# Attention phase rescheduled: row-maxima lookahead, unrolled ScalarE loops, split query gather and reordered per-head VectorE and TensorE work

A Trainium2 kernel in raw Bass, reviewed for correctness before it was run.

## The reference

~~~python
import numpy as np
import jax
import jax.numpy as jnp
def _softmax(x, axis=-1):
    return jax.nn.softmax(x, axis=axis)
def _gelu(x):
    return jax.nn.gelu(x, approximate=True)
def _silu(x):
    return jax.nn.silu(x)
def _sigmoid(x):
    return jax.nn.sigmoid(x)
def _layernorm(x, axis=-1, eps=1e-05):
    m = jnp.mean(x, axis=axis, keepdims=True)
    v = jnp.var(x, axis=axis, keepdims=True)
    return (x - m) / jnp.sqrt(v + eps)
def _scatter_add(tgt, idx, src, axis=0):
    return tgt.at[idx].add(src)
def _segment_sum(src, seg, n):
    return jax.ops.segment_sum(src, seg, n)
kernel_name = 'mk_adaln_d1_jaxref_r4_e992a8'
def setup_inputs(seed: int=0):
    np.random.seed(seed)
    _w = jnp.asarray
    def _L0_attn_setup():
        import jax, jax.numpy as jnp
        import numpy as np
        B, L, D = (2, 512, 256)
        H = 16
        DH = D // H
        FACTOR = 0.6
        U = max(1, min(L, int(FACTOR * L)))
        def _split_heads(x):
            b, l, d = x.shape
            return x.reshape(b, l, H, DH).transpose(0, 2, 1, 3)
        key = jax.random.key(seed)
        ks = jax.random.split(key, 9)
        s = 0.02
        return {'x': jax.random.normal(ks[0], (B, L, D), dtype=jnp.float32), 'Wq': jax.random.normal(ks[1], (D, D), dtype=jnp.float32) * s, 'bq': jnp.zeros((D,), dtype=jnp.float32), 'Wk': jax.random.normal(ks[2], (D, D), dtype=jnp.float32) * s, 'bk': jnp.zeros((D,), dtype=jnp.float32), 'Wv': jax.random.normal(ks[3], (D, D), dtype=jnp.float32) * s, 'bv': jnp.zeros((D,), dtype=jnp.float32), 'Wo': jax.random.normal(ks[4], (D, D), dtype=jnp.float32) * s, 'bo': jnp.zeros((D,), dtype=jnp.float32)}
    _L0_attn_in = _L0_attn_setup()
    def _L0_ffn_setup():
        import jax, jax.numpy as jnp
        import numpy as np
        B, SEQ, DIM = (2, 1024, 256)
        E, S = (8, 128)
        HID = 4 * DIM
        SCALE = DIM ** 0.5
        def rmsnorm(x, gamma):
            n = jnp.linalg.norm(x, axis=-1, keepdims=True)
            return x / jnp.maximum(n, 1e-12) * SCALE * gamma
        key = jax.random.key(seed)
        ks = jax.random.split(key, 4)
        w_init = lambda k, shape: jax.random.normal(k, shape, dtype=jnp.float32) * 0.02
        return {'x': jax.random.normal(ks[0], (B, SEQ, DIM), dtype=jnp.float32), 'norm_gamma': jnp.ones((DIM,), jnp.float32), 'slot_norm_gamma': jnp.ones((DIM,), jnp.float32), 'slot_embeds': jax.random.normal(ks[1], (E, S, DIM), dtype=jnp.float32), 'w1': w_init(ks[2], (E, DIM, HID)), 'b1': jnp.zeros((E, HID), jnp.float32), 'w2': w_init(ks[3], (E, HID, DIM)), 'b2': jnp.zeros((E, DIM), jnp.float32)}
    _L0_ffn_in = _L0_ffn_setup()
    _L0_c = _w((lambda *s: np.random.randn(*s).astype(np.float32) * 0.05)(2, 256))
    _L0_wmod = _w((lambda *s: np.random.randn(*s).astype(np.float32) * 0.05)(256, 6 * 256) * 256 ** (-0.5))
    _d = {'L0_attn_x': _L0_attn_in['x'], 'L0_attn_Wq': _L0_attn_in['Wq'], 'L0_attn_bq': _L0_attn_in['bq'], 'L0_attn_Wk': _L0_attn_in['Wk'], 'L0_attn_bk': _L0_attn_in['bk'], 'L0_attn_Wv': _L0_attn_in['Wv'], 'L0_attn_bv': _L0_attn_in['bv'], 'L0_attn_Wo': _L0_attn_in['Wo'], 'L0_attn_bo': _L0_attn_in['bo'], 'L0_ffn_norm_gamma': _L0_ffn_in['norm_gamma'], 'L0_ffn_slot_norm_gamma': _L0_ffn_in['slot_norm_gamma'], 'L0_ffn_slot_embeds': _L0_ffn_in['slot_embeds'], 'L0_ffn_w1': _L0_ffn_in['w1'], 'L0_ffn_b1': _L0_ffn_in['b1'], 'L0_ffn_w2': _L0_ffn_in['w2'], 'L0_ffn_b2': _L0_ffn_in['b2'], 'L0_c': _L0_c, 'L0_wmod': _L0_wmod}
    _x0 = _d['L0_attn_x']
    _d['L0_attn_x'] = jax.random.normal(jax.random.fold_in(jax.random.key(seed), 1), (2, 2048, 256), dtype=_x0.dtype)
    del _x0
    return _d
def reference(L0_attn_x, L0_attn_Wq, L0_attn_bq, L0_attn_Wk, L0_attn_bk, L0_attn_Wv, L0_attn_bv, L0_attn_Wo, L0_attn_bo, L0_ffn_norm_gamma, L0_ffn_slot_norm_gamma, L0_ffn_slot_embeds, L0_ffn_w1, L0_ffn_b1, L0_ffn_w2, L0_ffn_b2, L0_c, L0_wmod):
    def _L0_attn_ref(x, Wq, bq, Wk, bk, Wv, bv, Wo, bo):
        import jax, jax.numpy as jnp
        import numpy as np
        B, L, D = (2, 512, 256)
        H = 16
        DH = D // H
        FACTOR = 0.6
        U = max(1, min(L, int(FACTOR * L)))
        def _split_heads(x):
            b, l, d = x.shape
            return x.reshape(b, l, H, DH).transpose(0, 2, 1, 3)
        b, l, _ = x.shape
        scale = 1.0 / jnp.sqrt(jnp.asarray(DH, dtype=x.dtype))
        q = _split_heads(x @ Wq + bq)
        k = _split_heads(x @ Wk + bk)
        v = _split_heads(x @ Wv + bv)
        scores = jnp.einsum('bhqd,bhkd->bhqk', q, k) * scale
        sparsity = scores.max(axis=-1) - scores.mean(axis=-1)
        _, top_idx = jax.lax.top_k(sparsity, U)
        q_sel = jnp.take_along_axis(q, top_idx[..., None], axis=2)
        scores_sel = jnp.einsum('bhud,bhkd->bhuk', q_sel, k) * scale
        attn = jax.nn.softmax(scores_sel, axis=-1)
        out_sel = jnp.einsum('bhuk,bhkd->bhud', attn, v)
        bi = jnp.arange(b)[:, None, None]
        hi = jnp.arange(H)[None, :, None]
        out = jnp.zeros_like(q).at[bi, hi, top_idx].set(out_sel)
        out = out.transpose(0, 2, 1, 3).reshape(b, l, D)
        return out @ Wo + bo
    def _L0_ffn_ref(x, norm_gamma, slot_norm_gamma, slot_embeds, w1, b1, w2, b2):
        import jax, jax.numpy as jnp
        import numpy as np
        B, SEQ, DIM = (2, 1024, 256)
        E, S = (8, 128)
        HID = 4 * DIM
        SCALE = DIM ** 0.5
        def rmsnorm(x, gamma):
            n = jnp.linalg.norm(x, axis=-1, keepdims=True)
            return x / jnp.maximum(n, 1e-12) * SCALE * gamma
        xn = rmsnorm(x, norm_gamma)
        sn = rmsnorm(slot_embeds, slot_norm_gamma)
        logits = jnp.einsum('bnd,esd->bnes', xn, sn)
        dispatch = jax.nn.softmax(logits, axis=1)
        b, n, e, s = logits.shape
        combine = jax.nn.softmax(logits.reshape(b, n, e * s), axis=-1)
        slots = jnp.einsum('bnd,bnes->besd', xn, dispatch)
        h = jnp.einsum('besd,edh->besh', slots, w1) + b1[None, :, None, :]
        h = jax.nn.gelu(h, approximate=False)
        eo = jnp.einsum('besh,ehd->besd', h, w2) + b2[None, :, None, :]
        eo = eo.reshape(b, e * s, DIM)
        out = jnp.einsum('bmd,bnm->bnd', eo, combine)
        return out
    x = L0_attn_x
    mod = (_silu(L0_c) @ L0_wmod).reshape(L0_c.shape[0], 6, 1, -1)
    sa, ca, ga, sb, cb, gb = (mod[:, 0], mod[:, 1], mod[:, 2], mod[:, 3], mod[:, 4], mod[:, 5])
    ga = (2 * (ga >= 0) - 1) * jnp.maximum(jnp.abs(ga), 0.25)
    gb = (2 * (gb >= 0) - 1) * jnp.maximum(jnp.abs(gb), 0.25)
    h = _layernorm(x, axis=-1) * (1 + ca) + sa
    x = x + ga * _L0_attn_ref(h, L0_attn_Wq, L0_attn_bq, L0_attn_Wk, L0_attn_bk, L0_attn_Wv, L0_attn_bv, L0_attn_Wo, L0_attn_bo)
    h = _layernorm(x, axis=-1) * (1 + cb) + sb
    x = x + gb * _L0_ffn_ref(h, L0_ffn_norm_gamma, L0_ffn_slot_norm_gamma, L0_ffn_slot_embeds, L0_ffn_w1, L0_ffn_b1, L0_ffn_w2, L0_ffn_b2)
    return x
_drawn_inputs = setup_inputs
def setup_inputs(seed=0):
    import zlib
    import numpy as np
    out = dict(_drawn_inputs(seed))
    spreads = {'L0_attn_bq': (0.0, 0.8),
     'L0_attn_bk': (0.0, 0.8),
     'L0_attn_bv': (0.0, 0.8),
     'L0_attn_bo': (0.0, 0.329),
     'L0_ffn_norm_gamma': (1.0, 0.6),
     'L0_ffn_slot_norm_gamma': (1.0, 0.6),
     'L0_ffn_b1': (0.0, 0.8),
     'L0_ffn_b2': (0.0, 0.341)}
    factors = {'L0_attn_Wq': 8.0, 'L0_attn_Wk': 8.0, 'L0_attn_Wv': 8.0, 'L0_attn_Wo': 8.0}
    for name, (base, spread) in spreads.items():
        noise = np.random.default_rng([zlib.crc32(name.encode()), seed]).standard_normal(out[name].shape)
        drawn = base * np.exp(spread * noise) if base else spread * noise
        out[name] = jnp.asarray(drawn.astype(out[name].dtype))
    for name, factor in factors.items():
        out[name] = (out[name] * factor).astype(out[name].dtype)
    return out
~~~

## The kernel before

This version passed the check below.

Parts that the change does not touch are left out, as marked.

~~~python
from contextlib import ExitStack
import concourse.bass as bass
from concourse import mybir
F32 = mybir.dt.float32
BF16 = mybir.dt.bfloat16
FP16 = mybir.dt.float16
I32 = mybir.dt.int32
U32 = mybir.dt.uint32
ALU = mybir.AluOpType
ACT = mybir.ActivationFunctionType
AX = mybir.AxisListType
P = 128
LN_EPS = 1e-5
GATE_MIN = 0.25
NORM_MIN = 1e-12
class Count:
    def __init__(self, base=0):
        self.base, self.n = base, 0
    def next(self):
        self.n += 1
        return self.base + self.n
class Area:
# ... lines 23 to 45 left out
def adaln_block(nc, x, Wq, bq, Wk, bk, Wv, bv, Wo, bo, gamma, slot_gamma, slot_embeds,
                w1, b1, w2, b2, c, wmod, out):
    B, L, D = x.shape
    E, S, _ = slot_embeds.shape
    HID = w1.shape[2]
    H = 16
    DH = D // H
    U = int(0.6 * 512)
    M = E * S
    NT = L // P
    DC = D // P
    HC = HID // P
    SCALE = 1.0 / DH ** 0.5
    RMS = D ** 0.5
    HALF = L // 2
    G = 4
    GW = G * P
    NG = NT // G
    TERMS = 6 * DH
    UP = U + 1
    CH = (U + P - 1) // P
    PAIRS = H // 2
    ROUNDS = 16
    KBAR = HALF
    K1 = KBAR + 8
    K2 = K1 + HALF
    KW = K2 + HALF
    assert (B, L, D, S, HID, NT * H) == (2, 2048, 256, P, 1024, 256) and UP % 2 == 0
    q_parts = [nc.dram_tensor(f"q_parts{b}", [3, D, L], BF16).ap() for b in range(B)]
    k_parts = [nc.dram_tensor(f"k_parts{b}", [3, D, KW], BF16).ap() for b in range(B)]
    heads_out = [nc.dram_tensor(f"heads_out{b}", [L * H, DH], F32).ap() for b in range(B)]
    mod_dram = nc.dram_tensor("mod_rows", [B, 6 * D], F32).ap()
    with ExitStack() as ctx:
        def sb(name, shape, dt=F32):
            return ctx.enter_context(nc.sbuf_tensor(name, shape, dt))
        def sem(name):
            return ctx.enter_context(nc.semaphore(name))
        PS = ctx.enter_context(nc.psum_tensor("psum", [P, 8, 512], F32))
        X = sb("x_res", [P, B, NT, D])
# ... lines 85 to 92 left out
        SNT = sb("slots_T", [P, DC, M])
# ... lines 94 to 112 left out
        NM = sb("negmax_parts", [P, NT, H, 3], BF16)
        XN1 = sb("xn", [P, NT, D + 1])
        XN = XN1[:, :, 0:D]
# ... lines 116 to 118 left out
        V = a.take([NT, H, DH + 1])
        QN = a.take([NT, 3, D], BF16)
        OH = a.take([2, NT, UP], BF16)
        LS = Area(big).take([NT, M])
# ... lines 123 to 135 left out
        XH = a.take([2, G, D])
        hT = a.take([2, DC, GW])
        SPL = a.take([5, 3, GW], BF16)
        R1 = a.take([2, GW])
        KF = a.take([DC, GW])
        KD = a.take([GW])
        QF = a.take([2, 2, D])
        HB = a.take([DC, NG])
# ... lines 144 to 147 left out
        KS = [a.take([2056], BF16) for _ in range(2)]
        QS1 = [a.take([L], BF16) for _ in range(2)]
        SC = a.take([4, HALF])
        SMX = a.take([H, NT])
        SMN = a.take([H, NT])
        a = Area(work)
        K2S = [a.take([L], BF16) for _ in range(2)]
        SK = a.take([2, NT, TERMS + 6], BF16)
        QS = a.take([2, UP], BF16)
        stage_c = a.at
        PX = a.take([4, 2, UP])
        Vh = a.take([2, NT, 32])
        OS = a.take([CH * P])
        OR = a.take([CH, DH + 1])
        ORr = a.take([CH])
        ON = a.take([2, CH, DH])
        IDX = a.take([2, CH], U32)
# ... lines 165 to 171 left out
        MK = a.take([2, NT * H], BF16)
# ... lines 173 to 175 left out
        AO = a.take([4, D])
        AT = a.take([2, D])
        XS = a.take([2, D])
        XT = a.take([2, DC, P])
# ... lines 180 to 182 left out
        SL = a.take([D])
        SLT = a.take([DC, P])
        EB = a.take([D])
# ... lines 186 to 188 left out
        MXR = a.take([M])
        HBs = a.take([HC, P])
        CM = a.take([M])
# ... lines 192 to 194 left out
        Y = a.take([2, D])
        EO = sb("expert_out", [P, E, D])
# ... lines 197 to 252 left out
        def _(sp):
            for k in range(B):
                sp.dma_start(cT[:, :, k], c[k].rearrange("(c p) -> p c", p=P), allow_slow_non_contiguous=True).then_inc(cond_in, 16)
            sp.dma_start(wmods, wmod.rearrange("(c p) n -> p c n", p=P)).then_inc(cond_in, 16)
            sp.dma_start(X[:, 0], x_v[0]).then_inc(x_in[0], 16)
# ... lines 258 to 260 left out
            for dst, src in ((bqc, bq), (bkc, bk)):
                sp.dma_start(dst[:], src.rearrange("(c p) -> p c", p=P), allow_slow_non_contiguous=True).then_inc(params_in, 16)
            for dst, src in ((bqB[:], bq), (bvB[:], bv), (boB[:], bo), (gamB[:], gamma), (slotG, slot_gamma)):
                sp.dma_start(dst, rowv(src)).then_inc(params_in, 16)
            sp.dma_start(b1s[:], b1.rearrange("e (j p) -> p e j", p=P), allow_slow_non_contiguous=True).then_inc(params_in, 16)
            sp.wait_ge(mod_done, 1)
            sp.dma_start(mod_dram, modrow[0:B, :]).then_inc(mod_out, 16)
            sp.wait_ge(mod_out, 16)
            for k in range(2):
                for b in range(B):
                    sp.dma_start(modC[:, k, :, b], mod_dram[b, k * D:(k + 1) * D].rearrange("(c p) -> p c", p=P),
                                 allow_slow_non_contiguous=True).then_inc(mod_in, 16)
            for b in range(B):
                sp.dma_start(modR[:, b].rearrange("p k d -> p (k d)"),
# ... lines 275 to 282 left out
            for b in range(B):
# ... lines 284 to 297 left out
                sp.dma_start(k_parts[b][:, :, KBAR:K1].rearrange("r (c p) n -> p c r n", p=P)[:, 0], kbp[:, 0],
                             allow_slow_non_contiguous=True).then_inc(kbar_out, 16)
                sp.dma_start(k_parts[b][:, :, KBAR:K1].rearrange("r (c p) n -> p c r n", p=P)[:, 1], kbp[:, 1],
                             allow_slow_non_contiguous=True).then_inc(kbar_out, 16)
                for k in range(5):
                    sp.wait_ge(parts_out[k], 16 * 4 * (b + 1))
                sp.wait_ge(kbar_out, 32 * (b + 1))
                sp.wait_ge(hT_used, 2 + 4 * (b + 1))
                with sp.Fori(0, PAIRS) as i:
                    for par in range(2):
# ... lines 308 to 310 left out
                        for n in (3, 2, 1):
                            sp.dma_start(KS[par][at:at + n * DH, 0:K1 + HALF], k_parts[b][0:n, bass.ds(h0, DH), 0:K1 + HALF]).then_inc(kq_in[par], 16)
                            at += n * DH
                        at = 0
                        for r, n in ((0, 3), (1, 2), (2, 1)):
                            for k in range(n):
                                sp.dma_start(QS1[par][at:at + DH, :], q_parts[b][r, bass.ds(h0, DH), :]).then_inc(kq_in[par], 16)
                                at += DH
                sp.wait_ge(pads_ready, 3 * (b + 1))
                with sp.Fori(0, PAIRS) as i:
                    for par in range(2):
# ... lines 322 to 324 left out
                        for n in (3, 2, 1):
                            sp.dma_start(K2S[par][at:at + n * DH, :], k_parts[b][0:n, bass.ds(h0, DH), K1:KW]).then_inc(k2_in[par], 16)
                            at += n * DH
                for k in range(2):
                    sp.wait_ge(scattered[k], (b + 1) * PAIRS * CH * 16)
                sp.wait_ge(k2_used, (b + 1) * H + 2)
                with sp.Fori(0, NT // 4) as i:
# ... lines 332 to 334 left out
                with sp.Fori(0, E) as e:
# ... lines 336 to 339 left out
                    sp.wait_ge(eo_done, b * E + e)
                    sp.dma_start(B2, b2[bass.ds(e, 1), :].to_broadcast([P, D])).then_inc(w2_in, 16)
                with sp.Fori(0, NT // 2) as i:
                    for par in range(2):
# ... lines 344 to 349 left out
        def _(pool):
# ... lines 351 to 372 left out
            for b in range(B):
                K = 8 + 2 + 4
# ... lines 375 to 412 left out
                NMv = NM[:].rearrange("p t h r -> p (t h) r")
                pool.wait_ge(max_done, (b + 1) * H * NT + 4)
                g.tensor_copy(NMv[:, :, 0], nm).then_inc(pstep, 1)
                pool.wait_ge(pstep, ps.next())
# ... lines 417 to 428 left out
                pool.wait_ge(pads_ready, 3 * (b + 1))
                def build(i, par, n):
                    h = i * 2 + n
                    if n > 1 or b:
                        pool.wait_ge(p_used, b * 64 + i * 8 + ((n - 1) * 4 + 2))
                    pool.sem_inc(pool_held, 1)
                    g.tensor_copy(Vh[:, par, :, 0:DH + 1], V[:, :, bass.ds(h, 1)].rearrange("p t o r -> p t (o r)")).then_inc(vh_ready, 1)
                def scatter(i, par, n):
                    pool.wait_ge(on_ready, b * H + i * 2 + (n + 1))
# ... lines 438 to 470 left out
        def _(act):
# ... lines 472 to 480 left out
            for k in range(4):
                act.wait_ge(snT_ready, k + 1)
                s.activation(SNT[:, k // 2, (k % 2) * 512:(k % 2) * 512 + 512], PS[:, 4 + k], ACT.Identity).then_inc(snT_done, 1)
            for b in range(B):
                if b == 0:
# ... lines 486 to 493 left out
                def take_tokens(g):
                    for cc in range(DC):
                        act.wait_ge(xT_ready, b * 8 + g * 2 + cc + 1)
                        if cc == 0:
                            act.wait_ge(hT_used, b * 4 + g + 1)
                        s.activation(hT[:, g % 2, cc], PS[:, cc], ACT.Identity, bias=modC[:, 0, cc, b:b + 1],
                                     scale=modC[:, 1, cc, b:b + 1], accum_out=HB[:, cc, g:g + 1]).then_inc(hT_ready, 1)
                take_tokens(0)
                for g in range(NG):
                    m = 10 * (g // 2) + 4 * (g % 2)
                    for side in range(2):
                        for cc in range(DC):
                            u = g * 4 + side * 2 + cc
                            act.wait_ge(qk_ready, b * 16 + u + 1)
                            act.wait_ge(parts_out[m % 5], b * 64 + 16 * (m // 5))
                            s.activation(SPL[:, m % 5, 0], PS[:, 2 + u % 2], ACT.Identity,
                                         bias=(bqc, bkc)[side][:, cc:cc + 1]).then_inc(part1_ready, 1)
                            m += 2 if side and g % 2 else 1
                    if g < NG - 1:
                        take_tokens(g + 1)
                for k in range(5):
                    act.wait_ge(parts_out[k], 64 * (b + 1))
                with act.Fori(0, PAIRS) as i:
                    n = 0
                    for par in range(2):
                        for t in range(NT + 1):
                            act.wait_ge(diff_ready, b * (H * 17) + i * 34 + (n + 1))
                            if t < NT:
                                act.wait_ge(max_done, b * (H * NT) + i * 32 + (par * NT + t + 1))
                                s.activation(SC[:, t % 4], PS[:, 2 * (n % 2):2 * (n % 2) + 2].rearrange("p a n -> p (a n)"), ACT.Relu).then_inc(relu_done, 1)
                            else:
                                s.activation(SMN[:, bass.ds(i * 2 + par, 1)].rearrange("p o t -> p (o t)"), PS[:, 2 * (n % 2), 0:NT], ACT.Identity).then_inc(relu_done, 1)
                            n += 1
                def take_queries(i, par, n):
                    act.wait_ge(gathered, b * H + i * 2 + (n + 3))
                    s.activation(QS[0:TERMS + 5, par, 0:U], PS[0:TERMS + 5, 4, 0:U], ACT.Identity).then_inc(qs_ready, 1)
                def exps(i, par, gs):
                    for k in gs:
                        v = i * 16 + (par * 8 + k)
                        act.wait_ge(s_ready, b * 128 + v + 1)
                        act.wait_ge(p_used, b * 64 + i * 8 + (par * 4 + k // 2 + 1))
                        slot = k % 4
                        s.activation(PX[:, slot, :, 0:U], PS[:, 2 * (k % 2):2 * (k % 2) + 2, 0:U], ACT.Exp, scale=SCALE).then_inc(p_ready, 1)
                take_queries(0, 0, 0)
                def act_head(i, par, more):
                    exps(i, par, range(0, 7))
                    if more:
                        take_queries(i, 1 - par, par + 1)
                    exps(i, par, range(7, 8))
                with act.Fori(0, PAIRS - 1) as i:
                    for par in range(2):
                        act_head(i, par, True)
                act_head(PAIRS - 1, 0, True)
                act_head(PAIRS - 1, 1, False)
                act.wait_ge(oT_used, H * (b + 1))
                with act.Fori(0, NT // 2) as i:
                    for par in range(2):
                        act.wait_ge(aoT_ready, b * NT + i * 2 + (par + 5))
                        s.activation(AT[:, par], PS[:, par, 0:D], ACT.Identity).then_inc(at_ready, 1)
                act.wait_ge(var_ready, 3 + 3 * b)
                s.activation(rs_y[:], rs_v[:], ACT.Sqrt).then_inc(sqrt_done, 1)
                with act.Fori(0, NT) as t:
                    act.wait_ge(h2_ready, b * NT + t + 1)
                    act.wait_ge(ss_ready, b * NT + t + 1)
                    s.activation(sq, row(XN, t), ACT.Square, accum_out=ss[:, bass.ds(t, 1)]).then_inc(ss_ready, 1)
                act.wait_ge(var_ready, 4 + 3 * b)
                s.activation(rs_y[:], rs_v[:], ACT.Sqrt).then_inc(sqrt_done, 1)
                def turned(i, par, n):
                    act.wait_ge(xsT_ready, b * NT + i * 2 + (n + 1))
                    s.activation(XT[:, par], PS[:, par, 0:D].rearrange("p (c n) -> p c n", c=DC), ACT.Identity).then_inc(xt_ready, 1)
                def keep_logits(i, par):
                    act.wait_ge(lg_ready, b * NT + i * 2 + (par + 1))
                    s.activation(row(LS, i * 2 + par), PS[:, 2 + 2 * par:4 + 2 * par].rearrange("p a n -> p (a n)"), ACT.Identity).then_inc(lg_copied, 1)
                turned(0, 0, 0)
                with act.Fori(0, NT // 2 - 1) as i:
# ... lines 569 to 574 left out
                for k in range(2):
                    act.wait_ge(mxb_ready, 2 * b + k + 1)
                    s.activation(MXR[:, k * 512:(k + 1) * 512], PS[:, 6 + k], ACT.Identity).then_inc(mxr_ready, 1)
                def dispatch(e, n):
                    act.wait_ge(shift0_ready, b * E + e + (n + 1))
# ... lines 580 to 593 left out
                def combine_exp(i, par, n):
                    t = i * 2 + n
                    s.activation(E2[:, par], LS[:, t] if isinstance(t, int) else row(LS, t), ACT.Exp, bias=nrm[:, bass.ds(t, 1)],
                                 accum_out=z2[:, bass.ds(t, 1)]).then_inc(e2_ready, 1)
                def combine_turned(i, par):
                    act.wait_ge(e2x_ready, b * NT + i * 2 + (par + 1))
                    act.wait_ge(y_ready, b * NT + i * 2 + (par + 1))
                    s.activation(E2T[:, par].rearrange("p e n -> p (e n)"), PS[:, 2 * par:2 * par + 2].rearrange("p a n -> p (a n)"), ACT.Identity).then_inc(e2T_ready, 1)
                act.wait_ge(eo_ready, (b + 1) * E)
                act.wait_ge(eo_done, (b + 1) * E)
# ... lines 604 to 612 left out
        def _(dve):
# ... lines 614 to 680 left out
            for b in range(B):
# ... lines 682 to 784 left out
                def row_maximum(i, par, t):
                    n = par * NT + t
                    dve.wait_ge(base_ready, b * (H * NT) + i * 32 + (n + 1 + 2 * NT))
                    dve.wait_ge(relu_done, b * (H * 17) + i * 34 + (n + par + 3))
                    dve.sem_inc(vector_held, 1)
                    v.tensor_tensor_reduce(SC[:, t % 4], PS[:, 4 + 2 * (t % 2):6 + 2 * (t % 2)].rearrange("p a n -> p (a n)"), SC[:, t % 4], 1.0, -3.0e38,
                                           ALU.add, ALU.max, SMX[:, i * 2 + par, t:t + 1]).then_inc(max_done, 1)
                for h in range(H):
                    for t in range(NT):
                        row_maximum(h // 2, h % 2, t)
                dve.wait_ge(relu_done, (b + 1) * (H * 17) + 2)
                dve.wait_ge(max_done, (b + 1) * (H * NT) + 4)
                v.tensor_scalar(negmax[:].rearrange("p t h -> p h t"), SMX, -1.0, None, ALU.mult)
                v.tensor_tensor(spars[:].rearrange("p t h -> p h t"), SMX, SMN, ALU.subtract).then_inc(vstep, 1)
                dve.wait_ge(vstep, vs.next())
                spf = spars[:].rearrange("p t h -> p (t h)")
# ... lines 801 to 847 left out
                dve.wait_ge(rank_ready, b + 1)
                def onehot(i, par, n):
                    dve.wait_ge(gathered, b * H + i * 2 + (n + 1))
                    h = i * 2 + n
                    for t in range(NT):
                        last = v.tensor_scalar(OH[:, par, t], iota[:], rank[:, t, bass.ds(h, 1)], None, ALU.is_equal)
                    last.then_inc(oh_ready, 1)
                def build(i, par, n):
                    h = i * 2 + n
                    hd = i * (2 * DH) + n * DH
                    dve.wait_ge(gathered, b * H + i * 2 + (n + 1))
                    for at, r in enumerate((0, 0, 0, 1, 1, 2)):
                        v.tensor_copy(SK[:, par, :, at * DH:(at + 1) * DH], QN[:, :, r, bass.ds(hd, DH)])
                    v.tensor_copy(SK[:, par, :, TERMS:TERMS + 3], NM[:, :, bass.ds(h, 1)].rearrange("p t o r -> p t (o r)")).then_inc(sk_ready, 1)
                def indices(i, par, n):
                    dve.wait_ge(idx_ready, b * H + i * 2 + (n + 1))
                    dve.wait_ge(scattered[par], b * (PAIRS * CH * 16) + (i * (CH * 16) + (n // 2) * CH * 16))
                    v.tensor_scalar(IDX[:, par], PS[:, 7, CH * P:CH * P + CH], hcol[:, bass.ds(i * 2 + n, 1)], None, ALU.add).then_inc(idx_used, 1)
                def take_out(i, par):
                    dve.wait_ge(p_used, b * 64 + i * 8 + ((par + 1) * 4 + 2))
                    v.tensor_copy(OS[:, 0:U], PS[:, 6 - par, 0:U]).then_inc(os_ready, 1)
                def finish(i, par, n):
                    dve.wait_ge(oT_ready, b * H + i * 2 + (n + 1))
                    v.tensor_reduce(OR, PS[:, 7, 0:CH * P].rearrange("p (j g d) -> p j d g", g=4, d=32)[:, :, 0:DH + 1], AX.X, ALU.add).then_inc(oT_used, 1)
                    dve.wait_ge(oT_used, b * H + i * 2 + (n + 1))
                    v.reciprocal(ORr, OR[:, :, DH]).then_inc(vstep, 1)
                    dve.wait_ge(vstep, i * 2 + (vs.base + vs.n + n + 1))
                    v.tensor_tensor(ON[:, par], OR[:, :, 0:DH], ORr.rearrange("p (j o) -> p j o", o=1).to_broadcast([P, CH, DH]), ALU.mult).then_inc(on_ready, 1)
                def dve_head(i, par, first, last):
                    if not first:
                        finish(i, 1 - par, par - 1)
                    indices(i, par, par)
                    if not last:
                        build(i, par, par + 2)
                        onehot(i, par, par + 2)
                    take_out(i, par)
                dve.wait_ge(pads_ready, 3 * (b + 1))
                dve.wait_ge(qf_used, 8 * (b + 1) + 2)
                dve.wait_ge(nm_ready, b + 1)
                for par in range(2):
                    v.tensor_copy(SK[:, par, :, TERMS + 3:TERMS + 5], qidx[:])
                for par in range(2):
                    build(0, par, par)
                    onehot(0, par, par)
                dve_head(0, 0, True, False)
                dve_head(0, 1, False, False)
                with dve.Fori(1, PAIRS - 1) as i:
                    for par in range(2):
                        dve_head(i, par, False, False)
                dve_head(PAIRS - 1, 0, False, True)
                dve_head(PAIRS - 1, 1, False, True)
                finish(PAIRS - 1, 1, 1)
                vs = Count(vs.base + vs.n + H)
                n0 = vs.base + vs.n
# ... lines 902 to 920 left out
                with dve.Fori(0, NT // 2) as i:
                    for par in range(2):
                        t = i * 2 + par
                        v.scalar_tensor_tensor(out=row(XN, t), in0=row(X[:, b], t), scalar=mv[:, bass.ds(t, 1), 0], in1=modR[:, b, 2],
                                               op0=ALU.subtract, op1=ALU.mult).then_inc(xh2_ready, 1)
                    for par in range(2):
                        t = i * 2 + par
                        dve.wait_ge(xh2_ready, b * NT + i * 2 + (par + 1))
                        v.scalar_tensor_tensor(out=row(XN, t), in0=row(XN, t), scalar=rstd[:, bass.ds(t, 1)], in1=modR[:, b, 1],
                                               op0=ALU.mult, op1=ALU.add).then_inc(h2_ready, 1)
                v.memset(CM, -3.0e38).then_inc(cmax_done, 1)
# ... lines 932 to 963 left out
                def shift0(e, n):
                    v.tensor_tensor(E1[:, 0:NT // 2], LS[:, 0:NT // 2, bass.ds((e + n) * S, S)],
                                    MXR[:, bass.ds((e + n) * S, S)].rearrange("p (o s) -> p o s", o=1).to_broadcast([P, NT // 2, S]),
                                    ALU.subtract).then_inc(shift0_ready, 1)
                def slots_out(e, first):
                    dve.wait_ge(sl_ready, b * E + e + 1)
                    v.reciprocal(rz1[:], PS[:, 0, D:D + 1]).then_inc(vstep, 1)
                    dve.wait_ge(vstep, e * 2 + (n0 + (1 if first else 0)))
                    dve.wait_ge(slT_ready, b * E + e)
                    v.tensor_scalar(SL, PS[:, 0, 0:D], rz1[:, 0:1], None, ALU.mult).then_inc(sln_ready, 1)
# ... lines 974 to 976 left out
                def expert_out(e, m):
# ... lines 978 to 980 left out
                    dve.wait_ge(vstep, e * 2 + (n0 + 2 - m))
                    v.tensor_tensor(EO[:, bass.ds(e - m, 1)].rearrange("p o d -> p (o d)"), EB, modR[:, b, 3], ALU.mult).then_inc(eo_done, 1)
                def hidden(e):
                    dve.wait_ge(h_ready, b * E + e + 1)
                    dve.wait_ge(eo_ready, b * E + e)
                    v.tensor_tensor(HBs, PS[:, 2:4].rearrange("p a (j n) -> p (a j) n", n=P),
                                    b1s[:, bass.ds(e, 1)].rearrange("p o j -> p (o j)").rearrange("p (j o) -> p j o", o=1).to_broadcast([P, HC, P]),
                                    ALU.add).then_inc(hb_ready, 1)
                def dve_expert(e, first, last):
                    if not last:
                        dve.wait_ge(slh_ready, b * E + e + 1)
# ... lines 992 to 1013 left out
                with dve.Fori(0, NT // 2) as i:
                    for par in range(2):
                        t = i * 2 + par
                        dve.wait_ge(e2_ready, b * NT + i * 2 + (par + 1))
                        v.reciprocal(rz2[:, bass.ds(t, 1)], z2[:, bass.ds(t, 1)]).then_inc(vstep, 1)
                        dve.wait_ge(vstep, i * 2 + (n0 + par + 1))
                        dve.wait_ge(y_ready, b * NT + i * 2 + (par + 3))
                        dve.wait_ge(y_out[par], b * (NT // 2 * 16) + i * 16)
                        v.scalar_tensor_tensor(out=Y[:, par], in0=PS[:, 4 + par, 0:D], scalar=rz2[:, bass.ds(t, 1)], in1=row(X[:, b], t), op0=ALU.mult, op1=ALU.add).then_inc(y_done, 1)
                vs = Count(n0 + NT)
        @block.tensor
        def _(pe):
# ... lines 1026 to 1050 left out
            pe.wait_ge(consts_ready, 1)
            mm(PS[:, 3, 0:P], selh[0:H], selh[0:H], start=True, stop=True).then_inc(mod_ready, 1)
            pe.wait_ge(sn_ready, 1)
            for k in range(4):
# ... lines 1055 to 1058 left out
            for b in range(B):
# ... lines 1060 to 1076 left out
                for g in range(NG):
# ... lines 1078 to 1089 left out
                    for jj in range(2):
                        if g == NG - 1 and jj == 1:
                            mean_key()
                        for W, used, count, ready, bank in ((Wvs, v_used, g * 2 + jj + 1, v_ready, 4 + jj), (Wqs, qf_ready, max(0, g * 2 + jj - 1), qn_ready, 6 + jj)):
# ... lines 1094 to 1104 left out
                def differences(i, par, t):
                    n = par * (NT + 1) + t
                    par %= 2
                    if t == 0:
                        pe.wait_ge(kq_in[par], b * (PAIRS * 144) + i * 144 + (144 if n < 34 else 288))
                    pe.wait_ge(relu_done, b * (H * 17) + i * 34 + (n + 1))
                    if t < NT:
                        for k in range(2):
                            last = mm(PS[:, 2 * (n % 2) + k], QS1[par][0:TERMS, t * P:(t + 1) * P], KS[par][0:TERMS, k * 512:(k + 1) * 512], start=True, stop=True)
                    else:
                        for tt in range(NT):
                            last = mm(PS[:, 2 * (n % 2), tt:tt + 1], QS1[par][0:TERMS, tt * P:(tt + 1) * P], KS[par][0:TERMS, KBAR:KBAR + 1], start=True, stop=True)
                    last.then_inc(diff_ready, 1)
                def first_half(i, par, t):
                    pe.wait_ge(max_done, b * (H * NT) + i * 32 + (par * NT + t + 3))
                    for k in range(2):
                        last = mm(PS[:, 4 + 2 * (t % 2) + k], QS1[par][0:TERMS, t * P:(t + 1) * P], KS[par][0:TERMS, K1 + k * 512:K1 + (k + 1) * 512], start=True, stop=True)
                    last.then_inc(base_ready, 1)
                AHEAD = 3
                def pe_maxima(i, par, last):
                    for t in range(2, AHEAD):
                        differences(i, par, t)
                    for t in range(NT):
                        if t + AHEAD <= NT:
                            differences(i, par, t + AHEAD)
                        elif not last:
                            differences(i, par + 1, t + AHEAD - NT - 1)
                        first_half(i, par, t)
                differences(0, 0, 0)
                differences(0, 0, 1)
                with pe.Fori(0, PAIRS - 1) as i:
                    for par in range(2):
                        pe_maxima(i, par, False)
                pe_maxima(PAIRS - 1, 0, False)
                pe_maxima(PAIRS - 1, 1, True)
                pe.wait_ge(sp_ready, b + 1)
                spf = spars[:].rearrange("p t h -> p (t h)")
# ... lines 1142 to 1144 left out
                with pe.Fori(0, ROUNDS // 4) as i:
                    for q in range(4):
                        pe.wait_ge(cnt_ready, i * 4 + (b * ROUNDS + q + 1))
                        mm(PS[:, 1, 0:3], same_head[:], cnt[:, 0:3], start=True, stop=True).then_inc(tot_ready, 1)
                pe.wait_ge(masks_ready, b + 1)
                mT = PS[:, 2].bitcast(BF16)
# ... lines 1151 to 1154 left out
                for k in range(1, NT):
                    w = (NT - k) * H
                    mm(PS[:, 3].rearrange("p (g n) -> p g n", g=2)[:, :, k * H:NT * H], onesB[:], MK[:, :, 0:w], start=(k == 1), stop=False, skip_group_check=True)
                mm(PS[:, 3], below[:], MK.rearrange("p g n -> p (g n)"), start=False, stop=True, skip_group_check=True)
                for t in range(NT):
                    last = mm(PS[:, 4, 0:H], onesB[:], MK[:, 0, t * H:(t + 1) * H], start=(t == 0), stop=(t == NT - 1))
                last.then_inc(prefix_ready, 1)
                pe.wait_ge(rank_ready, b + 1)
                def gather(i, n, tiles):
                    if 0 in tiles:
                        pe.wait_ge(oh_ready, b * H + i * 2 + (n + 1))
                        pe.wait_ge(sk_ready, b * H + i * 2 + (n + 1))
                        pe.wait_ge(qs_ready, b * H + i * 2 + n)
                    for t in tiles:
                        last = mm(PS[0:TERMS + 5, 4, 0:U], SK[:, n % 2, t, 0:TERMS + 5], OH[:, n % 2, t, 0:U], start=(t == 0), stop=(t == NT - 1), skip_group_check=True)
                    if NT - 1 in tiles:
                        last.then_inc(gathered, 1)
                def scores(i, n, k):
                    if k == 0:
                        pe.wait_ge(qs_ready, b * H + i * 2 + (n + 1))
                        pe.wait_ge(k2_in[n % 2], b * (PAIRS * 48) + i * 48 + (n // 2 + 1) * 48)
                    pe.wait_ge(p_ready, b * 128 + i * 16 + (n * 8 + k + 1))
                    for kk in range(2):
                        kt = 2 * k + kk
                        last = mm(PS[:, 2 * (k % 2) + kk, 0:U], K2S[n % 2][0:TERMS + 3, kt * P:(kt + 1) * P], QS[0:TERMS + 3, n % 2, 0:U], start=True, stop=True)
                    last.then_inc(s_ready, 1)
                def values(i, n, k4):
                    if k4 == 0:
                        pe.wait_ge(vh_ready, b * H + i * 2 + (n + 1))
                        pe.wait_ge(oT_used, max(0, b * H + n - 1) if isinstance(i, int) and i == 0 else b * H + i * 2 + (n - 1))
                    pe.wait_ge(p_ready, b * 128 + i * 16 + (n * 8 + 2 * k4 + 4))
                    for q in range(4):
                        kt = 4 * k4 + q
                        last = mm(PS[32 * q:32 * q + 32, 6 - n % 2, 0:U], Vh[:, n % 2, kt], PX[:, kt // 2 % 4, kt % 2, 0:U], start=(kt < 4), stop=(kt >= NT - 4), skip_group_check=True)
                    last.then_inc(p_used, 1)
                def rows(i, n):
                    pe.wait_ge(idx_used, b * H + i * 2 + n)
                    for j in range(CH):
                        w = min(P, U - j * P)
                        last = mm(PS[0:w, 7, CH * P + j:CH * P + j + 1], QS[0:TERMS + 5, n % 2, j * P:j * P + w], idx_rows[0:TERMS + 5, 0:1], start=True, stop=True)
                    last.then_inc(idx_ready, 1)
                def turn(i, n):
                    pe.wait_ge(os_ready, b * H + i * 2 + (n + 1))
                    pe.wait_ge(oT_used, b * H + i * 2 + n)
                    for j in range(CH):
                        last = tr(PS[:, 7, j * P:(j + 1) * P], OS[:, j * P:(j + 1) * P], identF[:])
                    last.then_inc(oT_ready, 1)
                def pe_head(i, n, first, last):
                    for k4 in range(3):
                        scores(i, n, 2 * k4 + 2)
                        scores(i, n, 2 * k4 + 3)
                        values(i, n, k4)
                        if k4 == 1 and not last:
                            gather(i, n + 1, range(NT))
                        if k4 == 0:
                            rows(i, n)
                            if not first:
                                turn(i, n - 1)
                    pe.wait_ge(s_ready, b * 128 + i * 16 + (n * 8 + 8))
                    pe.sem_inc(k2_used, 1)
                    for k in range(2):
                        if not last:
                            scores(i, n + 1, k)
                    values(i, n, 3)
                gather(0, 0, range(NT))
                scores(0, 0, 0)
                scores(0, 0, 1)
                pe_head(0, 0, True, False)
                pe_head(0, 1, False, False)
                with pe.Fori(1, PAIRS - 1) as i:
                    for n in range(2):
                        pe_head(i, n, False, False)
                pe_head(PAIRS - 1, 0, False, False)
                pe_head(PAIRS - 1, 1, False, True)
                turn(PAIRS - 1, 1)
                pe.wait_ge(p_ready, (b + 1) * 128 + 2)
                pe.wait_ge(idx_used, (b + 1) * H)
                pe.wait_ge(oT_used, (b + 1) * H)
                with pe.Fori(0, NT // 4) as i:
                    for h2 in range(2):
                        for par in range(2):
                            j = h2 * 2 + par
                            pe.wait_ge(ao_in[j], b * (NT // 4 * 16) + i * 16 + 16)
                            pe.wait_ge(at_ready, b * NT + i * 4 + (j + 1))
                            for cc in range(DC):
                                last = tr(PS[:, par, cc * P:(cc + 1) * P], AO[:, j, cc * P:(cc + 1) * P], identF[:])
                            last.then_inc(aoT_ready, 1)
                        for par in range(2):
                            j = h2 * 2 + par
                            pe.wait_ge(at_ready, b * NT + i * 4 + (j + 3))
                            pe.wait_ge(x1_done, b * NT + i * 4 + (j + 1))
                            for cc in range(DC):
# ... lines 1247 to 1275 left out
                for k in range(2):
                    pe.wait_ge(diag_ready, 2 * b + k + 1)
                    mm(PS[:, 6 + k], onesF[:], CM[:, k * 512:(k + 1) * 512], start=True, stop=True).then_inc(mxb_ready, 1)
                def slots(e):
                    pe.wait_ge(sln_ready, b * E + e)
# ... lines 1281 to 1336 left out
_INS = ['L0_attn_x', 'L0_attn_Wq', 'L0_attn_bq', 'L0_attn_Wk', 'L0_attn_bk', 'L0_attn_Wv', 'L0_attn_bv',
        'L0_attn_Wo', 'L0_attn_bo', 'L0_ffn_norm_gamma', 'L0_ffn_slot_norm_gamma', 'L0_ffn_slot_embeds',
        'L0_ffn_w1', 'L0_ffn_b1', 'L0_ffn_w2', 'L0_ffn_b2', 'L0_c', 'L0_wmod']
_OUTS = [((2, 2048, 256), 'float32')]
def kernel(**inputs):
# ... lines 1342 to 1347 left out
    for name in _INS:
        a = _np.ascontiguousarray(inputs[name])
        arrays[f"in_{name}_dram"] = a
        args.append(nc.dram_tensor(f"in_{name}_dram", a.shape, _mybir.dt.from_np(a.dtype), kind="ExternalInput").ap())
    for i, (shape, dtype) in enumerate(_OUTS):
        dt = _mybir.dt.from_np(_np.dtype(dtype))
        args.append(nc.dram_tensor(f"out_{i}_dram", shape, dt, kind="ExternalOutput").ap())
# ... lines 1355 to 1358 left out
~~~

## The change

The change tightens the two attention loops. ScalarE's loops over head pairs become straight-line code over heads. TensorE runs the difference products two tiles ahead of the first-half products instead of three. In the second loop the one-hot query gather is cut into three parts spread over neighbouring heads. The index rows and the output turn move later in the head, and VectorE builds the gather operands of the head after next before it finishes the previous head, so that TensorE waits less.

~~~diff
--- before.py
+++ after.py
@@ -512,19 +512,18 @@
                     if g < NG - 1:
                         take_tokens(g + 1)
                 for k in range(5):
                     act.wait_ge(parts_out[k], 64 * (b + 1))
-                with act.Fori(0, PAIRS) as i:
-                    n = 0
-                    for par in range(2):
-                        for t in range(NT + 1):
-                            act.wait_ge(diff_ready, b * (H * 17) + i * 34 + (n + 1))
-                            if t < NT:
-                                act.wait_ge(max_done, b * (H * NT) + i * 32 + (par * NT + t + 1))
-                                s.activation(SC[:, t % 4], PS[:, 2 * (n % 2):2 * (n % 2) + 2].rearrange("p a n -> p (a n)"), ACT.Relu).then_inc(relu_done, 1)
-                            else:
-                                s.activation(SMN[:, bass.ds(i * 2 + par, 1)].rearrange("p o t -> p (o t)"), PS[:, 2 * (n % 2), 0:NT], ACT.Identity).then_inc(relu_done, 1)
-                            n += 1
+                n = 0
+                for h in range(H):
+                    for t in range(NT + 1):
+                        act.wait_ge(diff_ready, b * (H * 17) + (n + 1))
+                        if t < NT:
+                            act.wait_ge(max_done, b * (H * NT) + (h * NT + t + 1))
+                            s.activation(SC[:, t % 4], PS[:, 2 * (n % 2):2 * (n % 2) + 2].rearrange("p a n -> p (a n)"), ACT.Relu).then_inc(relu_done, 1)
+                        else:
+                            s.activation(SMN[:, h], PS[:, 2 * (n % 2), 0:NT], ACT.Identity).then_inc(relu_done, 1)
+                        n += 1
                 def take_queries(i, par, n):
                     act.wait_ge(gathered, b * H + i * 2 + (n + 3))
                     s.activation(QS[0:TERMS + 5, par, 0:U], PS[0:TERMS + 5, 4, 0:U], ACT.Identity).then_inc(qs_ready, 1)
                 def exps(i, par, gs):
@@ -539,13 +538,10 @@
                     exps(i, par, range(0, 7))
                     if more:
                         take_queries(i, 1 - par, par + 1)
                     exps(i, par, range(7, 8))
-                with act.Fori(0, PAIRS - 1) as i:
-                    for par in range(2):
-                        act_head(i, par, True)
-                act_head(PAIRS - 1, 0, True)
-                act_head(PAIRS - 1, 1, False)
+                for h in range(H):
+                    act_head(h // 2, h % 2, h < H - 1)
                 act.wait_ge(oT_used, H * (b + 1))
                 with act.Fori(0, NT // 2) as i:
                     for par in range(2):
                         act.wait_ge(aoT_ready, b * NT + i * 2 + (par + 5))
@@ -873,14 +869,14 @@
                     v.reciprocal(ORr, OR[:, :, DH]).then_inc(vstep, 1)
                     dve.wait_ge(vstep, i * 2 + (vs.base + vs.n + n + 1))
                     v.tensor_tensor(ON[:, par], OR[:, :, 0:DH], ORr.rearrange("p (j o) -> p j o", o=1).to_broadcast([P, CH, DH]), ALU.mult).then_inc(on_ready, 1)
                 def dve_head(i, par, first, last):
+                    if not last:
+                        build(i, par, par + 2)
+                        onehot(i, par, par + 2)
                     if not first:
                         finish(i, 1 - par, par - 1)
                     indices(i, par, par)
-                    if not last:
-                        build(i, par, par + 2)
-                        onehot(i, par, par + 2)
                     take_out(i, par)
                 dve.wait_ge(pads_ready, 3 * (b + 1))
                 dve.wait_ge(qf_used, 8 * (b + 1) + 2)
                 dve.wait_ge(nm_ready, b + 1)
@@ -1119,9 +1115,9 @@
                     pe.wait_ge(max_done, b * (H * NT) + i * 32 + (par * NT + t + 3))
                     for k in range(2):
                         last = mm(PS[:, 4 + 2 * (t % 2) + k], QS1[par][0:TERMS, t * P:(t + 1) * P], KS[par][0:TERMS, K1 + k * 512:K1 + (k + 1) * 512], start=True, stop=True)
                     last.then_inc(base_ready, 1)
-                AHEAD = 3
+                AHEAD = 2
                 def pe_maxima(i, par, last):
                     for t in range(2, AHEAD):
                         differences(i, par, t)
                     for t in range(NT):
@@ -1198,35 +1194,39 @@
                     pe.wait_ge(oT_used, b * H + i * 2 + n)
                     for j in range(CH):
                         last = tr(PS[:, 7, j * P:(j + 1) * P], OS[:, j * P:(j + 1) * P], identF[:])
                     last.then_inc(oT_ready, 1)
-                def pe_head(i, n, first, last):
+                CUTS = (0, 5, 11, NT)
+                def pe_head(i, n, first, later):
                     for k4 in range(3):
                         scores(i, n, 2 * k4 + 2)
                         scores(i, n, 2 * k4 + 3)
                         values(i, n, k4)
-                        if k4 == 1 and not last:
-                            gather(i, n + 1, range(NT))
-                        if k4 == 0:
+                        if k4 < 2 and later > 0:
+                            gather(i, n + 1, range(CUTS[k4 + 1], CUTS[k4 + 2]))
+                        if k4 == 2:
                             rows(i, n)
                             if not first:
                                 turn(i, n - 1)
                     pe.wait_ge(s_ready, b * 128 + i * 16 + (n * 8 + 8))
                     pe.sem_inc(k2_used, 1)
                     for k in range(2):
-                        if not last:
+                        if later > 0:
                             scores(i, n + 1, k)
                     values(i, n, 3)
+                    if later > 1:
+                        gather(i, n + 2, range(CUTS[0], CUTS[1]))
                 gather(0, 0, range(NT))
                 scores(0, 0, 0)
                 scores(0, 0, 1)
-                pe_head(0, 0, True, False)
-                pe_head(0, 1, False, False)
+                gather(0, 1, range(CUTS[0], CUTS[1]))
+                pe_head(0, 0, True, 2)
+                pe_head(0, 1, False, 2)
                 with pe.Fori(1, PAIRS - 1) as i:
                     for n in range(2):
-                        pe_head(i, n, False, False)
-                pe_head(PAIRS - 1, 0, False, False)
-                pe_head(PAIRS - 1, 1, False, True)
+                        pe_head(i, n, False, 2)
+                pe_head(PAIRS - 1, 0, False, 1)
+                pe_head(PAIRS - 1, 1, False, 0)
                 turn(PAIRS - 1, 1)
                 pe.wait_ge(p_ready, (b + 1) * 128 + 2)
                 pe.wait_ge(idx_used, (b + 1) * H)
                 pe.wait_ge(oT_used, (b + 1) * H)
~~~

## The check

The check is the build for the chip, then a run in the instruction-level simulator with its race detector on. The run must end, and the outputs must be finite and agree with the reference within bounds. The ways it can end:

A. it passes
B. a data race: two accesses to the same memory (SBUF, PSUM or DRAM) that nothing orders, a PSUM bank conflict among them
C. a semaphore race: a wait that different increments can meet, or an increment or clear that is not ordered with a wait and can change what the wait sees
D. deadlock or hang: instructions wait on each other for ever, whether the build finds the cycle, the simulator stops, or the run times out
E. NaN or inf turns up in an output or on the way
F. wrong values: finite, but they differ from the reference by more than the check allows
G. a read of memory that was never written or still holds another tile's data, or an access out of bounds
H. the build refuses the kernel: no space, an operand or instruction that the hardware rules do not allow, or a check of the builder such as low-precision accumulation
I. the chip stops the program with an error

## The review, before the run

**Maxima phase: count of `differences` per head (least trusted).** ScalarE consumes `NT + 1 = 17` units per head. For each one it waits `act.wait_ge(diff_ready, b * (H * 17) + (n + 1))`. TensorE must therefore issue 17 `differences` per head, tiles 0..16.

With `AHEAD = 3` it did. `for t in range(2, AHEAD)` gave tile 2, and the loop gave 3..16 for t = 0..13. At t = 14 and 15 it gave the next head's tiles 0 and 1. That is 1 + 14 + 2 = 17.

With `AHEAD = 2`, `range(2, AHEAD)` is empty. The loop gives 2..16 for t = 0..14. At t = 15 it calls `differences(i, par + 1, t + AHEAD - NT - 1)`, which is the next head's tile 0. That is 16. Tile 1 is issued only for head 0, by the prologue `differences(0, 0, 1)`. Every later head lacks tile 1 and one `diff_ready` increment.

**Trace for b = 0.** The final wait `(b + 1) * (H * 17) + 2` shows that `relu_done` starts at 2. `differences` with index n waits for `relu_done >= n + 1`, so relus 0..n-2 must be finished.

- Head 0: 17 units, and head 1's tile 0 brings `diff_ready` to 18.
- Head 1: TensorE goes straight to tile 2 (n = 19, banks 2 and 3) and `diff_ready` becomes 19. ScalarE's n = 18 accepts 19 and reads banks 0 and 1, which still hold tile 0's differences, so tile 1's rows get wrong maxima. The run continues with ScalarE one unit behind. The bank reuse stays ordered: n = 20 waits for `relu_done >= 21`, which includes relu 18. No race is visible here.
- End of head 1: head 2's tile 0 (n = 34) brings `diff_ready` to 34. That lets ScalarE finish n = 33, so `relu_done` is 2 + 34 = 36.
- Head 2: ScalarE's n = 34 waits for `diff_ready >= 35`. TensorE's next difference is tile 2, n = 36, which waits for `relu_done >= 37`. That needs relu 34, the one ScalarE is holding. Neither side can move.

No other `diff_ready` increment appears in the shown code. A nonzero starting value would have let the earlier version read banks too early. VectorE cannot help, since `row_maximum` for head 2 needs relu 34 as well.

**Unrolled ScalarE loops.** The waits have the same values as before with i and par written out. `SMN[:, h]` is the same slice as the dynamic one. `act_head(h // 2, h % 2, h < H - 1)` matches the old sequence. Safe.

**SC ring and banks 4–7.** `max_done` starts at 4. Relu t waits until maximum t-4 is done, which suits four slots, and `first_half` waits until maximum t-2. Unchanged and safe.

**Split gather, bank 4.** `CUTS` covers 0..5, 5..11 and 11..16. Heads 0 to 13 start the gather for n + 2. Head 14 only completes head 15's, and head 15 does none. The early `gather(0, 1, ...)` covers head 1. Each head thus gets 16 tiles with one start and one `gathered` increment.

The open group has bank 4 to itself. The Trainium skill's PSUM page says a first matmul clears bits only in its own bank and quadrants, so the scores in banks 0–3, the values in 5–6 and the turns in 7 do not disturb it. The tile-0 wait `qs_ready >= i * 2 + n` guards the previous reader of bank 4. Safe.

**VectorE reorder.** `build` and `onehot` for head n + 2 wait until head n is gathered, which happens in `pe_head` of n - 1. Moving them before `finish` closes no cycle.

**rows and turn at k4 == 2.** `rows(n)` needs `indices(n - 1)` and `turn(n - 1)` needs `take_out(n - 1)`; both come earlier on VectorE. `values(n + 1, 0)` needs `finish(n - 1)`, which follows this turn. QS of head n is replaced only after head n + 2 is gathered, later on TensorE. Safe.

**Shapes, dtypes, space.** No operand form or allocation changes that the build would refuse.

The second-phase edits hold up, but the run never reaches them. Without the stall, head 1's stale tile would already give wrong maxima.

Chances: A 2%, B 2%, C 1%, D 92%, E 0.5%, F 1.5%, G 0.5%, H 0.3%, I 0.2%.

Forecast: D.

## The result

The version deadlocked.

~~~text
DeadlockException: Deadlock detected!
simulate(): machine quiescent with 9 timeline(s) still parked — deadlock:
  core 0 I-13029: parked on SemWait { wait: SyncWait { sync_type: semaphore, id: 154, ant_name: Some("base_ready"), wait_mode: sem_ge_reg, wait_value: None, wait_reg: Some("SP_tmp_186") }, receive_overhead_ns: 0 }
  core 0 I-13303: parked on DeviceAcquire { device: Engine { engine: PE, component: WAIT_STAGE }, role: OTHER, parts: DeviceParts { mask: 65535, mode: 0 } }
  core 0 I-1666: parked on SemWait { wait: SyncWait { sync_type: semaphore, id: 153, ant_name: Some("diff_ready"), wait_mode: sem_ge_imm, wait_value: Some(35), wait_reg: None }, receive_overhead_ns: 4 }
  core 0 I-5018: parked on SemWait { wait: SyncWait { sync_type: semaphore, id: 154, ant_name: Some("base_ready"), wait_mode: sem_ge_imm, wait_value: Some(65), wait_reg: None }, receive_overhead_ns: 11 }
  core 0 I-919: parked on SemWait { wait: SyncWait { sync_type: semaphore, id: 157, ant_name: Some("sp_ready"), wait_mode: sem_ge_imm, wait_value: Some(1), wait_reg: None }, receive_overhead_ns: 8 }
  core 0 I-9730: parked on DeviceAcquire { device: Engine { engine: PE, component: WAIT_STAGE }, role: OTHER, parts: DeviceParts { mask: 65535, mode: 0 } }
  core 0 I-9730: parked on SemWait { wait: SyncWait { sync_type: semaphore, id: 155, ant_name: Some("relu_done"), wait_mode: sem_ge_reg, wait_value: None, wait_reg: Some("PE_tmp_9727") }, receive_overhead_ns: 29 }
  core 0 I-9731: parked on DeviceAcquire { device: Engine { engine: PE, component: WAIT_STAGE }, role: OTHER, parts: DeviceParts { mask: 65535, mode: 0 } }
  Core 0: PE waits for ACT, ACT waits for PE.
  The program has branches, so an instruction said to be still to come may never run.
  Core 0: PE is stuck at I-9730 (Matmult, kernel.py:1109): relu_done (Sem155) is 36 and must be >= 37. ACT I-1667 (Activation, kernel.py:522) would add 1, but comes 1 instruction after I-1666, where ACT is stuck; 509 more instructions would add to it.
  Core 0: ACT is stuck at I-1666 (EventSemaphore, just before kernel.py:522): diff_ready (Sem153) is 34 and must be >= 35. PE I-9731 (Matmult, kernel.py:1109) adds 1 on each pass of its loop, and PE is stuck in that loop at I-9730; 127 more instructions would add to it.
  Core 0: DVE is stuck at I-5018 (EventSemaphore, just before kernel.py:786): base_ready (Sem154) is 64 and must be >= 65. PE I-9738 (Matmult, kernel.py:1117) adds 1 on each pass of its loop, and PE is stuck in that loop at I-9730; 127 more instructions would add to it.
[cut]
~~~

## The repair

A later version passed the same check. Against the failing version:

~~~diff
--- before.py
+++ after.py
@@ -1112,28 +1112,27 @@
                             last = mm(PS[:, 2 * (n % 2), tt:tt + 1], QS1[par][0:TERMS, tt * P:(tt + 1) * P], KS[par][0:TERMS, KBAR:KBAR + 1], start=True, stop=True)
                     last.then_inc(diff_ready, 1)
                 def first_half(i, par, t):
                     pe.wait_ge(max_done, b * (H * NT) + i * 32 + (par * NT + t + 3))
                     for k in range(2):
                         last = mm(PS[:, 4 + 2 * (t % 2) + k], QS1[par][0:TERMS, t * P:(t + 1) * P], KS[par][0:TERMS, K1 + k * 512:K1 + (k + 1) * 512], start=True, stop=True)
                     last.then_inc(base_ready, 1)
                 AHEAD = 2
                 def pe_maxima(i, par, last):
-                    for t in range(2, AHEAD):
-                        differences(i, par, t)
+                    differences(i, par, AHEAD - 1)
                     for t in range(NT):
                         if t + AHEAD <= NT:
                             differences(i, par, t + AHEAD)
                         elif not last:
                             differences(i, par + 1, t + AHEAD - NT - 1)
                         first_half(i, par, t)
-                differences(0, 0, 0)
-                differences(0, 0, 1)
+                for t in range(AHEAD - 1):
+                    differences(0, 0, t)
                 with pe.Fori(0, PAIRS - 1) as i:
                     for par in range(2):
                         pe_maxima(i, par, False)
                 pe_maxima(PAIRS - 1, 0, False)
                 pe_maxima(PAIRS - 1, 1, True)
                 pe.wait_ge(sp_ready, b + 1)
                 spf = spars[:].rearrange("p t h -> p (t h)")
                 for k in range(2):
                     last = tr(PS[:, 0, k * P:(k + 1) * P], spf[:, k * P:(k + 1) * P], identF[:])
~~~

## Which parts matter

Each of these was run through the same check:

- only the part of the repair at lines 1121 to 1122 (from `for t in range(2, AHEAD):`) of the failing version: failed with a data race ("PsumBankConflict: PSUM bank conflict (core 0): Activation READ(psum) and the earlier PE WRITE(psum) both use PSUM bank 2, partitions 0-31, and nothing orders them: the earlier instruction is PE instruction #160 and engine Activation is only synchronized with PE instructions through #159. Two engines may not access one 2048-byte PSUM bank within the same 32-partition quadrant at the same time, reads included and whether or not their bytes overlap (here partitions 0-127 on PE and 0-127 on Activation): the bank is one single-ported RAM per partition and the")
- only the part of the repair at lines 1129 to 1130 (from `differences(0, 0, 0)`) of the failing version: deadlocked, as before

## Why

**The fault.** ScalarE consumes `NT + 1` = 17 difference units per head, one for each pass of `for t in range(NT + 1):`. TensorE must issue 17 × 16 = 272 of them per batch.

With `AHEAD = 3` it issued 2 in the prologue, 1 + 14 + 2 = 17 for each of 15 heads, and 1 + 14 for the last head: 272. With `AHEAD = 2` the line `for t in range(2, AHEAD):` is empty. The branch `if t + AHEAD <= NT:` issues tiles 2 to 16, and `elif not last:` issues only the next head's tile 0. Tile 1 is issued once, by the prologue's `differences(0, 0, 1)`. The total is 2 + 15 × 16 + 15 = 257, because each head after head 0 lacks tile 1.

**Why it stops at head 2 (b = 0).** The reported 36 fits a `relu_done` that starts at 2. Difference n waits for `relu_done` >= n + 1, so activations 0 to n - 2 must be done. Activation n waits for `diff_ready` >= n + 1. One missing unit therefore still lets TensorE through; two do not.

- After head 1, `diff_ready` is 17 + 1 + 15 = 33. Head 2's tile 0 (n = 34) makes it 34. Activations 0 to 33 finish and `relu_done` is 36.
- ScalarE's program stands at I-1666, the wait for `diff_ready` >= 35 before activation 34. The activation that adds to `relu_done`, I-1667, comes one instruction later.
- TensorE's next difference is head 2's tile 2: i = 1, n = 2 within the pair, wait value 34 + 2 + 1 = 37. It stands at I-9730. I-9731, which adds to `diff_ready`, comes after it.
- So ScalarE waits for TensorE's later matmul, and TensorE waits for ScalarE's later activation. These are the tool's 34 of 35 and 36 of 37.

VectorE is a bystander. Its wait for head 2's first tile is 32 + 0 + 1 + 32 = 65, and `first_half(i, par, 0)` stands after the stuck difference.

**What the repair does.** `differences(i, par, AHEAD - 1)` at the head of `pe_maxima` issues tile 1 for every head, so a middle head has 1 + 15 + 1 = 17. The new prologue, `for t in range(AHEAD - 1):`, issues only tile 0, because `pe_maxima` now supplies head 0's tile 1. The total is 1 + 15 × 17 + 16 = 272. This cures the fault: every unit is computed once, in the order in which ScalarE reads it.

The runs of parts show that both places are needed.

- **Lines 1121 to 1122 alone.** Head 0's tile 1 is issued twice, 273 units in all. Both issues wait for `relu_done` >= 2, which already holds. The second write to banks 2 and 3 is therefore not ordered against the activation that the first one released. That matches the reported conflict on bank 2 between an Activation read and a PE write that is one instruction past the last synchronised one.
- **Lines 1129 to 1130 alone.** Head 0 loses its tile 1 as well, 256 units in all, and the run deadlocks. By the same arithmetic it would stop one head earlier, at head 1's tile 2, but the printed result gives no numbers.

**What is not involved.** The repair leaves the unrolled ScalarE loops, `CUTS` and the split gather, the `rows` and `turn` move and the `dve_head` reorder as they were, and that version passed. Restoring `AHEAD = 3` alone, with the other edits kept, would also balance the count (not run).

**Not settled.** The initialisation of `relu_done` lies in lines left out; 2 is inferred from the tool's value and from the wait `(b + 1) * (H * 17) + 2`.

## On a chip

A chip would hang too: the Trainium skill's page on debugging hangs lists an unsatisfiable set of semaphore waits among the kernel-level causes, and the two waits here can never be met. By the code, head 1's tile 1 would already have been taken from stale PSUM before the stop, so the checker is not objecting to something harmless.

## The review in hindsight

The review was right in cause, place and letter. The deciding step was counting `differences` per head at the new `AHEAD`: "That is 16. Tile 1 is issued only for head 0". It then carried the shortfall forward to `diff_ready` 34 against 35 and `relu_done` 36 against 37, the tool's exact numbers. It also saw that one missing unit is tolerated and two are not.

One detail is wrong. It says ScalarE's n = 18 reads banks 0 and 1, "which still hold tile 0's differences". Head 1's tile 0 is n = 17, and `2 * (n % 2)` puts it in banks 2 and 3. Banks 0 and 1 were last written by head 0: its tile 14 (n = 14), with 16 columns of bank 0 overwritten by the mean unit (n = 16). The data are stale either way, so neither the stall nor the forecast changes.

For VectorE it named the wait on relu 34. The tool shows VectorE held at `base_ready`, the wait that stands first in `row_maximum`. Its clearing of the second-phase edits is borne out by the repaired version, which keeps them and passed.

## What to carry to other kernels

When a lookahead constant changes, recount prologue, steady state and last trip against what the consumer takes per trip; a fill loop such as `range(2, AHEAD)` can become empty without any error. Check that each tile is issued exactly once: here the second missing tile deadlocked the run, the first having been passed over with stale data, and a doubled one gave a PSUM bank conflict. With two buffers in flight a shortfall can be tolerated for one trip, so trace at least three trips before calling the waits balanced. Change the prologue and the loop together, since either half of this repair alone failed.
